# A change to a kernel

A Trainium2 kernel in raw Bass. Each change is traced through the code before it is run; then its result is given, and at the end why.

## The inputs

From the reference program:

~~~python
kernel_name = 'mk_gnn_resnorm_d2_gnn_r8_f34a00'
~~~

The reference program's inputs, by name, type and shape:

~~~text
x: float32 [3125, 1024]
src: int32 [50000]
dst: int32 [50000]
L0_gnn_W: float32 [1024, 1024]
L0_gnn_att_src: float32 [4, 256]
L0_gnn_att_dst: float32 [4, 256]
L0_gnn_bias: float32 [1024]
L1_gnn_rms_w: float32 [1024]
L1_gnn_W_down: float32 [1024, 256]
L1_gnn_Wl: float32 [256, 256]
L1_gnn_Wr: float32 [256, 256]
L1_gnn_att: float32 [4, 64]
L1_gnn_W_up: float32 [256, 1024]
~~~

## The kernel

This version passes the check below. Parts that the changes do not touch are left out, as marked.

~~~python
import concourse.bass as bass
from concourse import mybir
from contextlib import ExitStack
F32 = mybir.dt.float32
I32 = mybir.dt.int32
BF16 = mybir.dt.bfloat16
ALU = mybir.AluOpType
ACT = mybir.ActivationFunctionType
AX = mybir.AxisListType
P = 128
N, E, D, H, C = 3125, 50000, 1024, 4, 256
HID = 256
HD = HID // H
KD = D // P
KH = HID // P
NT = -(-N // P)
NP = NT * P
# ... lines 18 to 20 left out
NC = -(-E // P)
NCF = E // P
E_LAST = E - NCF * P
NB = 4
U = 4
LOWT = BF16
WN = 64
NW = -(-N // WN)
NWP = 2 * NT
T = -(-(NC + NW - 1) // (2 * U)) * 2 * U
MISS = 4096.0
TB = T // NB
NG = T // U
NGC = -(-NC // U)
RINGC = 64
# ... lines 36 to 42 stand in the diff
LN_EPS = 1e-5
RMS_EPS = 1e-6
DEN_EPS = 1e-16
POOL_HEADS = 3
PARTS = 3
W9 = 2 * H + 1
XLW = HID + H
XRW = HID + 2 * H
HS = HD + 2
def wait(eng, sem, value):
    if not isinstance(value, int) or value > 0:
        eng.wait_ge(sem, value)
class Chain:
    def __init__(self, eng, sem, per=0, base=0):
        self.eng, self.sem, self.per, self.base, self.k = eng, sem, per, base, 0
# ... lines 58 to 65 left out
    last = n + max(lag for lag, _ in stages)
    first = ahead + -ahead % ring
# ... lines 68 to 89 left out
def bc(ap, shape):
    return ap.to_broadcast(shape)
class StepTiles:
    def __init__(self, eng, dtab, name, steps=U, tiles=NT):
        self.eng, self.dtab, self.steps, self.tiles = eng, dtab, steps, tiles
        self.regs = [eng.alloc_register(f"{name}_d{j}") for j in range(steps)]
# ... lines 96 to 98 left out
class PoolGather:
    def __init__(self, pool, rows, bound):
        self.pool, self.bound, self.rows = pool, bound, rows
        pool.reg_mov(bound, rows - 1)
    def wait(self, sem, value):
        if isinstance(value, int) and value <= 0:
            return
        self.pool.wait_ge(sem, value)
        self.pool.reg_alu(self.bound, self.bound, self.rows - 1, ALU.min)
    def rows_of(self, out, table, idx):
        return self.pool.indirect_dma_start(out, None, table, bass.IndirectOffsetOnAxis(ap=idx, axis=0),
                                            bounds_check=self.bound, oob_is_err=False)
ROW = E // 125
EC = -(-E // P)
E_TAIL = E - (P - 1) * EC
KEYS = N
KEY_BLOCKS = E // KEYS
def order_edges(nc, sem, psum, dst, src, dst_t, src_t, bound, load_weights, arena,
                constants):
    assert KEY_BLOCKS * KEYS == E and ROW * 125 == E
    with ExitStack() as ph:
        def sb(name, shape, dt=F32):
            return ph.enter_context(nc.sbuf_tensor("order_" + name, shape, dt))
# ... lines 122 to 127 left out
        pair = sb("pair", [P, 2, EC], I32)
        dst_key = sb("dst_key", [P, EC])
        block_i, key, below, within_i, within = (arena[:, i * KEYS:(i + 1) * KEYS] for i in range(5))
# ... lines 131 to 197 left out
            def _(pe):
                pe.wait_ge(s_falls, 1)
                nc.tensor.matmul(psum[0:1, 0, 0:1], row_falls[:], one[:], start=True, stop=True).then_inc(s_falls, 1)
# ... lines 201 to 241 left out
def gnn_kernel(nc, x, src, dst, w0, att_s, att_d, bias, rms_w, w_down, wl, wr, att1, w_up, out):
    dst_t = nc.dram_tensor("dst_ordered", (E,), I32, kind="Internal").ap()
    src_t = nc.dram_tensor("src_ordered", (E,), I32, kind="Internal").ap()
# ... lines 245 to 250 stand in the diff
    xl_t = nc.dram_tensor("xl_table", (NP, XLW), F32, kind="Internal").ap()
    top = ExitStack()
    def sem(name):
        return top.enter_context(nc.semaphore(name))
    setup_sems = []
    def setup_sem(name):
        setup_sems.append(nc.alloc_semaphore(name=name))
        return setup_sems[-1]
    with top:
        def keep(name, shape, dt=F32):
            return top.enter_context(nc.sbuf_tensor(name, shape, dt))
        ident = keep("ident", [P, P])
        iotar = keep("iotar", [P, P])
        pidx = keep("pidx", [P, 1])
# ... lines 265 to 267 left out
        csrc = keep("csrc", [P, T], I32)
        isfirst = keep("isfirst", [P, T])
        tabs = keep("tabs", [P, T], I32)
        dtab, wtab, ctab, tick = tabs[0:1, :], tabs[32:33, :], tabs[64:65, :], tabs[96:97, :]
# ... lines 272 to 278 left out
        acc = keep("acc", [P, NT, D])
        zacc = keep("zacc", [P, NWP, W9])
        front = top.enter_context(ExitStack())
        w_sb = front.enter_context(nc.sbuf_tensor("w0_sb", [P, KD, D], F32))
# ... lines 283 to 294 stand in the diff
            w9f = w9[:].rearrange("p t n -> p (t n)")
            atts, attd = w9f[:, 0:D], w9f[:, D:2 * D]
# ... lines 297 to 299 left out
            GROUPS, COLS = 4, 32
            QUADS = [range(q, min(q + GROUPS, NPAIR)) for q in range(0, NPAIR, GROUPS)]
            aT = w9f[:, 0:len(QUADS) * 2 * P].rearrange("p (q n) -> p q n", q=len(QUADS))
            W_FIRST = 3
            HALF = 4 * GROUPS
# ... lines 305 to 357 left out
            s_csrc = setup_sem("s_csrc")
# ... lines 359 to 362 left out
            s_lt = setup_sem("s_ltst")
            s_tp = setup_sem("s_tp")
            s_tq = setup_sem("s_tq")
            s_wa = setup_sem("s_wa")
            s_xi = [setup_sem(f"s_xi{p}") for p in range(NPAIR)]
            s_tr = setup_sem("s_tr")
            s_xT = setup_sem("s_xT")
            s_am = setup_sem("s_am")
# ... lines 371 to 376 stand in the diff
                sp.dma_start(atts, att_s.rearrange("h c -> (h c)").partition_broadcast(P)).then_inc(s_att, 16)
                sp.dma_start(attd, att_d.rearrange("h c -> (h c)").partition_broadcast(P)).then_inc(s_att, 16)
                for k in range(KD):
                    sp.dma_start(w_sb[:, k, :], w0[k * P:(k + 1) * P, :]).then_inc(s_w[k >= W_FIRST], 16)
# ... lines 381 to 440 left out
            with nc.Block() as block:
                @block.gpsimd
                def _(pool):
                    pool.wait_ge(s_ct, 1)
                    pool.dma_start(edge_t.rearrange("(b p) n -> p b n", b=NB),
                                   ct[:].rearrange("p b f k -> p b (f k)")).then_inc(s_et, 16)
                    gather = PoolGather(pool, T, bound)
                    pool.wait_ge(s_ci, 1)
                    pool.wait_ge(s_et, 16)
# ... lines 450 to 455 stand in the diff
                    load_x(sp, range(2))
                    with nc.allow_non_contiguous_dma(reason="one word of each chunk"):
# ... lines 458 to 460 left out
                    first = sp.dma_start(dx[0:1, 0, 1:P + 2], dst[0:P + 1].rearrange("(a k) -> a k", a=1))
# ... lines 462 to 478 left out
                    sp.wait_ge(s_low, 1)
# ... lines 480 to 486 stand in the diff
                def _(act):
                    def evict(t):
                        act.wait_ge(s_tr, t + 1)
                        r = t % 2
                        nc.scalar.activation(acc[:, t, :], psum[:, 2 * r:2 * r + 2].rearrange("p b n -> p (b n)"),
                                             ACT.Copy).then_inc(s_xT, 1)
# ... lines 493 to 576 left out
                def _(dve):
# ... lines 578 to 631 left out
                                                        op0=ALU.mult, op1=ALU.add))
# ... lines 633 to 639 stand in the diff
                    for b in range(NB):
# ... lines 641 to 692 left out
        with ExitStack() as ph:
            def sb(name, shape, dt=F32):
                return ph.enter_context(nc.sbuf_tensor(name, shape, dt))
            xp_st = sb("xp_st", [P, 2, D])
            bias_bc = sb("bias_bc", [P, D])
            lt = sb("lt_bc", [P, GU, U, P], BF16)
# ... lines 699 to 705 stand in the diff
            cf, cb = (a[:].rearrange("p i j e -> p (i j e)").bitcast(F32)[0:H, 0:T + 1] for a in (low_bc, onehot_low))
            cin = sb("l0_cin", [TB, 2, NB, H])
            KEPT = 12
            v, sv, fw, bw = (acc[0:TB, KEPT + 2 * i:KEPT + 2 * i + 2, :].rearrange("p t (b h e) -> p (t b) h e", b=2, h=H)
                             for i in range(4))
            assert NB == 4 and KEPT + 8 < NU and GU * NU == NG
            s_bias = sem("p1_bias")
# ... lines 713 to 725 stand in the diff
            s_vd = sem("scan_v")
# ... lines 727 to 730 left out
            def pairs(eng, unit):
                for u in range(2):
                    unit(u, u, u)
                with eng.Fori(1, PICK_UNITS // 2) as pair:
                    for r in range(2):
                        unit(2 * pair + r, r, 0)
# ... lines 737 to 742 stand in the diff
                    def store_xp(u, s, m):
                        sp.wait_ge(s_xe, u + 1)
                        sp.dma_start(xp_t[bass.ds(u * P, P), :], xp_st[:, s, :]).then_inc(s_xs[s], 16)
                    pipelined(sp, NT - 1, [(0, store_xp)], 2, 2)
                    sp.wait_ge(s_xe, NT)
                    for i in range(2):
                        sp.dma_start(xp_t[(NT - 1) * P:(NT - 1) * P + WN, i * 512:(i + 1) * 512],
# ... lines 750 to 760 stand in the diff
                                      local_t[bass.ds(g * U, U), :].rearrange("j e -> (j e)").partition_broadcast(P))\
# ... lines 762 to 770 stand in the diff
                    clear(zacc[:].rearrange("p t n -> p (t n)"))
                    act.wait_ge(s_xp, NU)
# ... lines 773 to 797 left out
                def _(pe):
                    tiles = StepTiles(pe, dtab, "p1")
                    def look_up(g, i, s):
                        ds = tiles.load(g)
                        pe.wait_ge(s_ot, g + 1)
                        wait(pe, s_at, g - 1)
                        for j in range(U):
                            last = nc.tensor.matmul(
# ... lines 806 to 848 stand in the diff
                    pe.wait_ge(s_lg, NG)
# ... lines 850 to 894 left out
                @block.vector
# ... lines 896 to 906 stand in the diff
                                                ALU.is_equal).then_inc(s_ot, 1)
                    def reduce(g, i, s):
# ... lines 909 to 918 stand in the diff
                        last.then_inc(s_es, 1)
                        nc.vector.tensor_copy(w9[:, bass.ds(g * U, U), H:2 * H], at_dst[:, i, :, H:2 * H])
# ... lines 921 to 946 stand in the diff
                            dve.wait_ge(s_bias, 16)
                        dve.wait_ge(s_xp, u + 1)
# ... lines 949 to 984 stand in the diff
                    nc.vector.memset(cf, -BIG)
                    nc.vector.memset(cb, -BIG)
                    for b in range(NB):
                        dve.wait_ge(scan["t1"], b + 1)
# ... lines 989 to 1053 left out
        with ExitStack() as ph:
            def sb(name, shape, dt=F32):
                return ph.enter_context(nc.sbuf_tensor(name, shape, dt))
# ... lines 1057 to 1067 left out
                def _(pool):
                    nc.gpsimd.memset(acc[:, NU:NT, :], 0.0).then_inc(s_zero, 1)
                    gather = PoolGather(pool, N, bound)
                    for i in range(2):
                        gather.wait(s_xs[i], 16 * ((NT - 1) // 2))
                    gather.wait(s_last_xp, 32)
                    for i in range(T):
                        g, j = i // U, i % U
                        if i == 2 * U:
                            gather.wait(s_clr, 1)
                        gather.wait(s_mm, i - 3 * U + 1)
                        gather.rows_of(slots[g % 3][:, j, :], xp_t, isrc[:, i:i + 1]).then_inc(s_r[g % 3][j], 16)
                @block.scalar
                def _(act):
                    def weights(g, s, m):
                        s = s % 2
                        act.wait_ge(s_o, g + 1)
                        for j in range(U):
                            wait(act, s_mm, (g - 2) * U + j + 1)
                            for h in range(H):
                                last = nc.scalar.activation(wone[:, s, j, h, :], onehot[:, s, j, :], ACT.Copy,
                                                            scale=w9[:, bass.ds(g * U + j, 1), h:h + 1].rearrange("p a b -> p (a b)"))
                            last.then_inc(s_pa, 1)
                    pipelined(act, NG, [(0, weights)], 6, 6)
# ... lines 1092 to 1139 left out
                    group(NG, 0, NG // 2, False, True)
        front.close()
# ... lines 1142 to 1148 stand in the diff
                return ph.enter_context(nc.sbuf_tensor(name, shape, dt))
            zn = sb("zn", [P, NT, W9])
# ... lines 1151 to 1177 left out
            both = sb("both", [P, H])
# ... lines 1179 to 1190 left out
            with nc.Block() as block:
# ... lines 1192 to 1332 left out
                def _(dve):
# ... lines 1334 to 1399 left out
                    def self_logit(t, s, m):
# ... lines 1401 to 1411 left out
                        nc.vector.tensor_tensor(xrt[:, XLW:XRW], relu_part[:], both[:], ALU.add).then_inc(S["sf"], 1)
# ... lines 1413 to 1420 stand in the diff
        with ExitStack() as ph:
            def sb(name, shape, dt=F32):
                return ph.enter_context(nc.sbuf_tensor(name, shape, dt))
# ... lines 1424 to 1433 stand in the diff
            s_att = sem("q_att")
# ... lines 1435 to 1449 stand in the diff
                    gather = PoolGather(pool, N, bound)
                    for g in range(NGC + 2):
                        if g >= 2:
                            gather.wait(s_r[g % 2], 64 * (g // 2))
                            gather.wait(s_fetched, g - 2)
# ... lines 1455 to 1484 left out
                def _(act):
# ... lines 1486 to 1494 left out
                    def self_logits(g, s, m):
                        s2 = s % 2
                        act.wait_ge(s_pg, g + 1)
                        nc.scalar.activation(w9[:, bass.ds(g * U, U), 0:2 * H], psum[:, 4 * s2:4 * s2 + 4, HID:XRW],
# ... lines 1499 to 1509 stand in the diff
                    pipelined(act, NG, [(0, next_load), (LTR, self_logits)], 2 * LTR, LTR,
                              stops=[(n + LTR, lambda b=b: take_self(b)) for b, n in enumerate(PE_STOPS)])
                @block.tensor
                def _(pe):
                    tiles = StepTiles(pe, dtab, "q1")
                    chunks = StepTiles(pe, ctab, "q1_c", U, NGC * U)
                    slot = [pe.alloc_register(f"q1_slot{j}") for j in range(U)]
                    last_group = pe.alloc_register("q1_last")
                    group_of = pe.alloc_register("q1_last_bounded")
                    def group(g, s2, m):
# ... lines 1520 to 1523 left out
                        ss = [pe.snap(r, min_val=0, max_val=RINGC - 1) for r in slot]
                        pe.reg_alu(last_group, chunks.regs[U - 1], 2, ALU.logical_shift_right)
# ... lines 1526 to 1548 stand in the diff
                        for h in range(H):
# ... lines 1550 to 1552 left out
                        last.then_inc(scan["t1"], 1)
# ... lines 1554 to 1558 left out
                def _(dve):
                    def onehots(g, s, m):
                        dve.wait_ge(s_lt[s], 16 * m + 16)
                        wait(dve, s_pg, g - 1)
                        nc.vector.tensor_scalar(onehot_t[:, s % 2].rearrange("p j e -> p (j e)"),
                                                lt[:, s].rearrange("p j e -> p (j e)"), pidx[:], None,
                                                ALU.is_equal).then_inc(s_ot, 1)
# ... lines 1566 to 1594 left out
                    def join(b):
                        link(nc.vector.tensor_tensor(fw[:, b], fw[:, b], bw[:, b], ALU.max))
                        dve.wait_ge(scan["sv"], scan.base["sv"] + b + 1)
# ... lines 1598 to 1608 stand in the diff
                    pipelined(dve, NG, [(0, next_onehots), (1, reduce)], 4, LTR,
                              stops=[stop for b, n in enumerate(PE_STOPS) for stop in (
# ... lines 1611 to 1617 stand in the diff
        s_x1 = [sem(f"f_x1{i}") for i in range(2)]
        with ExitStack() as ph:
            def sb(name, shape, dt=F32):
                return ph.enter_context(nc.sbuf_tensor(name, shape, dt))
            U2 = 2 * U
# ... lines 1623 to 1630 left out
            def first_loads(sp):
# ... lines 1632 to 1634 left out
                for a in range(2):
                    sp.dma_start(xl_in[WN * a:WN * (a + 1)],
                                 xl_t[:, a * P:(a + 1) * P].rearrange("(w n) c -> n w c", n=WN)).then_inc(s_last[1], 16)
                for t in range(2):
                    sp.dma_start(x1_in[:, t, :], x1_t[t * P:(t + 1) * P, :]).then_inc(s_x1[t], 16)
            weigh_edges(nc, scan, "l1", psum, w9, ident, isfirst, rs_f, rs_b, lead, pen, any_f, any_b, [acc1, acc1_odd],
# ... lines 1641 to 1649 stand in the diff
            def sums_of(j):
                return (j, 0) if j < U2 - 1 else (SHARED, 2 * HS)
            with nc.Block() as block:
                @block.sync
                def _(sp):
                    def load(g, s, m):
                        if isinstance(g, int) and g < FIRST:
                            return
                        wait(sp, s_ma, (g - 2) * U2)
                        wait(sp, s_mp, g - 2)
                        load_rows(sp, g, s)
                    pipelined(sp, NG2, [(0, load)], 3, 3)
                @block.gpsimd
                def _(pool):
                    waits = PoolGather(pool, N, bound)
                    def weigh(g, s, m):
                        r, m3, s = s % 3, 2 * m + s // 3, s % 2
                        waits.wait(s_mm, (g - 1) * U2)
                        waits.wait(s_r[r], 16 * m3 + 16)
                        nc.gpsimd.tensor_tensor(
                            msg[:, s, :, 0:POOL_HEADS, 0:HD],
                            rows[:, r, :, 0:POOL_HEADS * HD].rearrange("p j (h c) -> p j h c", c=HD),
                            bc(w9[:, bass.ds(g * U2, U2), 0:POOL_HEADS].unsqueeze(3), [P, U2, POOL_HEADS, HD]),
                            ALU.mult).then_inc(s_mp, 1)
                    pipelined(pool, NG2, [(0, weigh)], 6, 6)
# ... lines 1675 to 1712 left out
                def _(dve):
# ... lines 1714 to 1736 left out
                    for j in range(U2):
# ... lines 1738 to 1743 stand in the diff
            total = sb("total9", [P, NWP, 2])
# ... lines 1745 to 1895 left out
def weigh_edges(nc, scan, tag, psum, w9, ident, isfirst, rs_f, rs_b, lead, pen, any_f, any_b, sums,
                first_rows, buffers, early, s_vd):
    with ExitStack() as ph:
        def sb(name, shape, dt=F32):
            return ph.enter_context(nc.sbuf_tensor(f"{tag}_{name}", shape, dt))
        v, sv, fw, bw = buffers
# ... lines 1902 to 1906 left out
            def _(sp):
                if first_rows[0] == "sync":
                    first_rows[1](sp)
            @block.gpsimd
            def _(pool):
                if first_rows[0] == "gpsimd":
                    first_rows[1](pool)
                for a in sums:
                    nc.gpsimd.memset(a, 0.0)
# ... lines 1916 to 2028 left out
~~~

## The check

Each version is built for the chip and then run in the instruction-level simulator with its race detector on. The run must end, and the outputs must be finite and agree with the reference within bounds. A version can fail by a data race, a semaphore race, a deadlock, NaN or inf, wrong values, a read of memory that it has not written, or a refusal by the build. The simulator fills memory that was never written with NaN and refuses most reads of bytes that still belong to an earlier tile.

## Change 1, to the kernel above

~~~diff
--- before.py
+++ after.py
@@ -36,7 +36,11 @@
 GU = 5
 NU = NG // GU
 LAG = 3
+PICKS = (2, 4)
 PICK_UNITS = NGC // GU
+PICKED = [q for q in range(PICK_UNITS * GU) if q % GU in PICKS]
+FETCHED = [q for q in range(NGC) if q not in PICKED]
+NPICK = len(PICKED)
 NO_DST = 8191
 BIG = 1e30
 SLOPE = 0.2
@@ -245,6 +249,7 @@
     edge_t = nc.dram_tensor("edge_table", (T, 4 * P), F32, kind="Internal").ap()
     local_t = nc.dram_tensor("local_dst", (T, P), BF16, kind="Internal").ap()
     low_t = nc.dram_tensor("src_low", (T, P), BF16, kind="Internal").ap()
+    as_t = nc.dram_tensor("a_src_table", (NP, H), F32, kind="Internal").ap()
     xp_t = nc.dram_tensor("xp_table", ((NT - 1) * P + WN, D), F32, kind="Internal").ap()
     x1_t = nc.dram_tensor("x1_table", (NP, D), F32, kind="Internal").ap()
     xe_t = nc.dram_tensor("edge_rows", (NG, P, U * XLW), F32, kind="Internal").ap()
@@ -283,12 +288,27 @@
         ga = front.enter_context(nc.sbuf_tensor("ga", [P, NGC * U, H], F32))
         nt0 = front.enter_context(nc.sbuf_tensor("nt0", [P, NT, PARTS, 2 * H], BF16))
         as0 = front.enter_context(nc.sbuf_tensor("as0", [P, NT, PARTS, H], BF16))
-        chi = front.enter_context(nc.sbuf_tensor("chi", [P, NGC, U], F32))
+        chi = front.enter_context(nc.sbuf_tensor("chi", [P, NPICK, U], F32))
         xT_all = acc[:].rearrange("p t (k n) -> p t k n", k=KD)
         bound = nc.gpsimd.alloc_register("row_bound")
         psum = top.enter_context(nc.psum_tensor("banks", [P, 8, 512], F32))
         s_xp = sem("p1_xp")
+        s_ga = [sem(f"p1_ga{i}") for i in range(2)]
+        s_fetched = sem("p1_fetched")
+        EARLY = 1
         FIRST_K = 4
+        def fetch_sources(pool, turns):
+            gather = PoolGather(pool, N, bound)
+            for p in turns:
+                if p >= 2:
+                    gather.wait(s_ga[p % 2], 64 * (p // 2))
+                    q = FETCHED[p - 2]
+                    gather.wait(s_fetched, q)
+                    nc.gpsimd.memset(tick[:, q:q + 1], 0).then_inc(s_fetched, 2 if q + 1 in PICKED else 1)
+                if p < len(FETCHED):
+                    for c in range(FETCHED[p] * U, (FETCHED[p] + 1) * U):
+                        gather.rows_of(ga[:, c, :], as_t, csrc[:, c:c + 1]).then_inc(s_ga[p % 2], 16)
+            return gather
         with ExitStack() as ph:
             def sb(name, shape, dt=F32):
                 return ph.enter_context(nc.sbuf_tensor(name, shape, dt))
@@ -371,6 +391,7 @@
             s_ac = setup_sem("s_ac")
             s_at = setup_sem("s_at")
             s_all = setup_sem("s_all")
+            s_as = setup_sem("s_as")
             s_low = setup_sem("s_low")
             s_lowst = setup_sem("s_lowst")
             def load_weights(sp):
@@ -450,6 +471,9 @@
                     for b in range(NB):
                         gather.rows_of(st[:, b, :, :].rearrange("p f k -> p (f k)"), edge_t, cii[:, b:b + 1])\
                               .then_inc(s_st, 16)
+                    pool.wait_ge(s_csrc, 1)
+                    pool.wait_ge(s_as, 32)
+                    fetch_sources(pool, range(EARLY))
                 @block.sync
                 def _(sp):
                     sp.wait_ge(s_pad, 4)
@@ -480,7 +504,13 @@
                     sp.dma_start(low_t.rearrange("(b p) n -> p b n", b=NB), low16).then_inc(s_lowst, 16)
                     sp.wait_ge(s_l16, 1)
                     sp.dma_start(local_t.rearrange("(b p) n -> p b n", b=NB), lrow16).then_inc(s_lt, 16)
+                    as_rows = as_t.rearrange("(t p) h -> p t h", p=P)
+                    with nc.allow_non_contiguous_dma(reason="four words a node"):
+                        for i, tiles in enumerate((slice(0, HALF), slice(HALF, NT))):
+                            sp.wait_ge(s_all, i + 1)
+                            sp.dma_start(as_rows[:, tiles, :], a_all[:, tiles, 0:H]).then_inc(s_as, 16)
                     sp.wait_ge(s_et, 16)
+                    sp.wait_ge(s_as, 32)
                     sp.wait_ge(s_lt, 16)
                     sp.wait_ge(s_lowst, 16)
                 @block.scalar
@@ -633,7 +663,9 @@
                     link(nc.vector.scalar_tensor_tensor(out=toff[:], in0=toff[:], scalar=float(WN), in1=dneg[:],
                                                         op0=ALU.mult, op1=ALU.add))
                     dve.wait_ge(s_cs, 1)
-                    nc.vector.tensor_copy(chi[:].rearrange("p q j -> p (q j)"), psum[:, 5, 0:NGC * U])
+                    for n, i in enumerate(PICKS):
+                        nc.vector.tensor_copy(chi[:, n::2, :], psum[:, 5, 0:PICK_UNITS * GU * U]
+                                              .rearrange("p (q j) -> p q j", j=GU * U)[:, :, i * U:(i + 1) * U])
                     nc.vector.tensor_copy(csrc[:], psum[:, 7, 0:T]).then_inc(s_csrc, 1)
                     dve.wait_ge(s_lowst, 16)
                     dve.wait_ge(s_st, 16 * NB)
@@ -699,7 +731,7 @@
             onehot_t = sb("onehot_t", [P, 2, U, P], BF16)
             at_dst = sb("at_dst", [P, GU, U, 2 * H])
             esum = sb("esum", [P, 2, U, H])
-            low_bc = sb("low_bc", [P, GU, U, P], BF16)
+            low_bc = sb("low_bc", [P, 2, U, P], BF16)
             onehot_low = sb("onehot_low", [P, 2, U, P], BF16)
             onehot_hi = sb("onehot_hi", [P, 2, U, NT])
             picked = sb("picked", [P, U, NT, H])
@@ -713,13 +745,13 @@
             s_xe = sem("p1_xe")
             s_xs = [sem(f"p1_xs{i}") for i in range(2)]
             s_lt = [sem(f"p1_lt{i}") for i in range(GU)]
+            s_low = [sem(f"p1_low{i}") for i in range(2)]
             s_ot = sem("p1_ot")
             s_pg = sem("p1_pg")
             s_at = sem("p1_at")
             s_es = sem("p1_es")
             s_lg = sem("p1_lg")
             s_hl = sem("p1_onehot_low")
-            s_hh = sem("p1_onehot_hi")
             s_hp = sem("p1_looked_up")
             s_hm = sem("p1_chosen")
             s_hd = sem("p1_picked")
@@ -737,6 +769,9 @@
                 for u in range(2 * (PICK_UNITS // 2), NU):
                     unit(u, u % 2, u)
             with nc.Block() as block:
+                @block.gpsimd
+                def _(pool):
+                    fetch_sources(pool, range(EARLY, len(FETCHED) + 2))
                 @block.sync
                 def _(sp):
                     sp.dma_start(bias_bc[:], bias.partition_broadcast(P)).then_inc(s_bias, 16)
@@ -750,11 +785,11 @@
                                      xp_st[WN * i:WN * (i + 1), 0, 0:512]).then_inc(s_last_xp, 16)
                 @block.scalar
                 def _(act):
-                    def load_low(q, i):
-                        wait(act, s_hl, q - (GU - 1))
-                        act.dma_start(low_bc[:, i].rearrange("p j e -> p (j e)"),
-                                      low_t[bass.ds(q * U, U), :].rearrange("j e -> (j e)").partition_broadcast(P))\
-                           .then_inc(s_lt[i], 16)
+                    def load_low(u, n):
+                        wait(act, s_hl, 2 * u + n - 1)
+                        act.dma_start(low_bc[:, n].rearrange("p j e -> p (j e)"),
+                                      low_t[bass.ds((GU * u + PICKS[n]) * U, U), :].rearrange("j e -> (j e)")
+                                      .partition_broadcast(P)).then_inc(s_low[n], 16)
                     def load_lt(g, i):
                         wait(act, s_ot, g - (GU - 1))
                         act.dma_start(lt[:, i].rearrange("p j e -> p (j e)"),
@@ -762,9 +797,9 @@
                            .then_inc(s_lt[i], 16)
                     def unit(u, r, static):
                         for i in range(GU):
+                            if i % 2 == 0 and i // 2 < 2 and static < PICK_UNITS:
+                                load_low(u, i // 2)
                             load_lt(GU * u + i, i)
-                            if GU * static + i < NGC:
-                                load_low(GU * u + i, i)
                     pairs(act, unit)
                     def clear(sums):
                         nc.scalar.activation(sums, bc(pidx[:], [P, sums.shape[1]]), ACT.Copy, scale=0.0)
@@ -806,43 +841,41 @@
                                 psum[:, 4 + s, j * PARTS * 2 * H:(j + 1) * PARTS * 2 * H], onehot_t[:, s, j, :],
                                 nt0[:, bass.ds(ds[j], 1)].rearrange("p a k n -> p (a k n)"), start=True, stop=True)
                         last.then_inc(s_pg, 1)
-                    def look_up_sources(q, s):
-                        pe.wait_ge(s_hl, q + 1)
-                        wait(pe, s_hm, q - 1)
+                    def look_up_sources(u, n):
+                        pe.wait_ge(s_hl, 2 * u + n + 1)
+                        wait(pe, s_hm, 2 * u + n)
                         for j in range(U):
                             for k in range(PARTS):
-                                last = nc.tensor.matmul(psum[:, 6 + s, j * NT * H:(j + 1) * NT * H], onehot_low[:, s, j, :],
+                                last = nc.tensor.matmul(psum[:, 6, j * NT * H:(j + 1) * NT * H], onehot_low[:, n, j, :],
                                                         as0[:, :, k, :], start=(k == 0), stop=(k == PARTS - 1))
                         last.then_inc(s_hp, 1)
-                    def halves(u, r, n0, n1):
-                        if n0 == 0:
+                    def products(u, r, k0, k1):
+                        if k0 == 0:
                             wait(pe, s_xe, u - 1)
-                        for n in range(n0, n1):
-                            k, i = divmod(n, 2)
-                            if isinstance(u, int) and u == NT - 1:
+                        for k in range(k0, k1):
+                            for i in range(2):
+                                if isinstance(u, int) and u == NT - 1:
+                                    last = nc.tensor.matmul(
+                                        psum[WN * i:WN * (i + 1), 2 * r], xT_all[:, u, k, 0:WN],
+                                        w_sb[:, k, i * 512:(i + 1) * 512], start=(k == 0), stop=(k == KD - 1))
+                                    continue
                                 last = nc.tensor.matmul(
-                                    psum[WN * i:WN * (i + 1), 2 * r], xT_all[:, u, k, 0:WN],
+                                    psum[:, 2 * r + i], xT_all[:, u, k, :],
                                     w_sb[:, k, i * 512:(i + 1) * 512], start=(k == 0), stop=(k == KD - 1))
-                                continue
-                            last = nc.tensor.matmul(
-                                psum[:, 2 * r + i], xT_all[:, u, k, :],
-                                w_sb[:, k, i * 512:(i + 1) * 512], start=(k == 0), stop=(k == KD - 1))
-                        if n1 == 2 * KD:
+                        if k1 == KD:
                             last.then_inc(s_xp, 1)
-                    def products(u, r, k0, k1):
-                        halves(u, r, 2 * k0, 2 * k1)
                     for k in range(FIRST_K, KD):
                         for i in range(2):
                             last = nc.tensor.matmul(psum[:, i], xT_all[:, 0, k, :], w_sb[:, k, i * 512:(i + 1) * 512],
                                                     start=False, stop=(k == KD - 1))
                     last.then_inc(s_xp, 1)
-                    SLICES = ((0, 3), (3, 6), (6, 9), (9, 12), (12, 16))
+                    SLICES = ((0, 2), (2, 4), (4, 6), (6, 7), (7, 8))
                     def unit(u, r, static):
-                        for i, (n0, n1) in enumerate(SLICES):
+                        for i, (k0, k1) in enumerate(SLICES):
                             look_up(GU * u + i, i, (GU * r + i) % 2)
-                            if GU * static + i < NGC:
-                                look_up_sources(GU * u + i, (GU * r + i) % 2)
-                            halves(u + 1, 1 - r, n0, n1)
+                            if i in (1, 3) and static < PICK_UNITS:
+                                look_up_sources(u, i // 2)
+                            products(u + 1, 1 - r, k0, k1)
                     for u in range(NU):
                         unit(u, u % 2, u)
                     products(23, 1, 0, 2)
@@ -896,11 +929,10 @@
                 def _(dve):
                     nc.vector.tensor_copy(w9[:, :, 2 * H], isfirst[:])
                     chunks = StepTiles(dve, ctab, "p1_c", U, NGC * U)
-                    def loaded(i, m):
-                        both = m + 1 if not isinstance(m, int) else min(m + 1, -(-(NGC - i) // GU))
-                        return 16 * (m + 1) + 16 * both
+                    last_group = dve.alloc_register("p1_last")
+                    group_of = dve.alloc_register("p1_last_bounded")
                     def onehots(g, i, s, m):
-                        dve.wait_ge(s_lt[i], loaded(i, m))
+                        dve.wait_ge(s_lt[i], 16 * m + 16)
                         wait(dve, s_pg, g - 1)
                         nc.vector.tensor_scalar(onehot_t[:, s].rearrange("p j e -> p (j e)"),
                                                 lt[:, i].rearrange("p j e -> p (j e)"), pidx[:], None,
@@ -909,10 +941,13 @@
                         dve.wait_ge(s_pg, g + 1)
                         pv = psum[:, 4 + s, 0:U * PARTS * 2 * H].rearrange("p (j k n) -> p j n k", k=PARTS, n=2 * H)
                         nc.vector.tensor_reduce(out=at_dst[:, i], in_=pv, op=ALU.add, axis=AX.X).then_inc(s_at, 1)
-                    def logits(g, i, s):
+                    def logits(g, i, s, picks):
                         cs = chunks.load(g)
+                        dve.reg_alu(last_group, chunks.regs[U - 1], 2, ALU.logical_shift_right)
+                        dve.reg_alu(group_of, last_group, 0, ALU.max)
                         dve.wait_ge(s_at, g + 1)
-                        dve.wait_ge(s_hd, min(g + 1, NGC) if isinstance(g, int) else g + 1)
+                        wait(dve, s_hd, picks)
+                        dve.wait_ge(s_fetched, dve.snap(group_of, min_val=0, max_val=NGC - 1) + 1)
                         for j in range(U):
                             last = nc.vector.tensor_tensor(esum[:, s, j], at_dst[:, i, j, 0:H],
                                                            ga[:, bass.ds(cs[j], 1), :].rearrange("p a n -> p (a n)"), ALU.add)
@@ -921,26 +956,24 @@
                         dve.wait_ge(s_es, g + 1)
                         nc.vector.scalar_tensor_tensor(out=w9[:, bass.ds(g * U, U), 0:H], in0=esum[:, s], scalar=SLOPE,
                                                        in1=esum[:, s], op0=ALU.mult, op1=ALU.max).then_inc(s_lg, 1)
-                    def compare_sources(q, i, s, m):
-                        dve.wait_ge(s_lt[i], loaded(i, m))
-                        wait(dve, s_hp, q - 1)
-                        nc.vector.tensor_scalar(onehot_low[:, s].rearrange("p j e -> p (j e)"),
-                                                low_bc[:, i].rearrange("p j e -> p (j e)"), pidx[:], None,
+                    def compare_sources(u, n):
+                        dve.wait_ge(s_low[n], 16 * u + 16)
+                        wait(dve, s_hp, 2 * u + n - 1)
+                        nc.vector.tensor_scalar(onehot_low[:, n].rearrange("p j e -> p (j e)"),
+                                                low_bc[:, n].rearrange("p j e -> p (j e)"), pidx[:], None,
                                                 ALU.is_equal).then_inc(s_hl, 1)
                         nc.vector.tensor_tensor(
-                            onehot_hi[:, s], bc(iotar[:, 0:NT].unsqueeze(1), [P, U, NT]),
-                            bc(chi[:, bass.ds(q, 1), :].rearrange("p a j -> p (a j)").unsqueeze(2), [P, U, NT]),
-                            ALU.is_equal).then_inc(s_hh, 1)
-                    def pick_sources(q, s):
-                        dve.wait_ge(s_hh, q + 1)
-                        wait(dve, s_hd, q)
-                        dve.wait_ge(s_hp, q + 1)
+                            onehot_hi[:, n], bc(iotar[:, 0:NT].unsqueeze(1), [P, U, NT]),
+                            bc(chi[:, bass.ds(2 * u + n, 1), :].rearrange("p a j -> p (a j)").unsqueeze(2), [P, U, NT]),
+                            ALU.is_equal)
+                    def pick_sources(u, n):
+                        dve.wait_ge(s_hp, 2 * u + n + 1)
                         nc.vector.tensor_tensor(
-                            picked[:], psum[:, 6 + s, 0:U * NT * H].rearrange("p (j t h) -> p j t h", j=U, t=NT),
-                            bc(onehot_hi[:, s].unsqueeze(3), [P, U, NT, H]), ALU.mult).then_inc(s_hm, 1)
-                        dve.wait_ge(s_hm, q + 1)
+                            picked[:], psum[:, 6, 0:U * NT * H].rearrange("p (j t h) -> p j t h", j=U, t=NT),
+                            bc(onehot_hi[:, n].unsqueeze(3), [P, U, NT, H]), ALU.mult).then_inc(s_hm, 1)
+                        dve.wait_ge(s_hm, 2 * u + n + 1)
                         nc.vector.tensor_reduce(
-                            out=ga[:, bass.ds(q * U, U), :],
+                            out=ga[:, bass.ds((GU * u + PICKS[n]) * U, U), :],
                             in_=picked[:].rearrange("p j t h -> p j h t"), op=ALU.add, axis=AX.X).then_inc(s_hd, 1)
                     def evict_xp(u, r, m):
                         if isinstance(u, int) and u == 0:
@@ -949,36 +982,41 @@
                         wait(dve, s_xs[r], 16 * m)
                         nc.vector.tensor_tensor(xp_st[:, r], psum[:, 2 * r:2 * r + 2].rearrange("p a b -> p (a b)"),
                                                 bias_bc[:], ALU.add).then_inc(s_xe, 1)
-                    def turn(u, r, i, static):
-                        g, first, last = GU * u + i, GU * static + i, static == NU
-                        s, s1 = (GU * r + i) % 2, (GU * r + i - 1) % 2
+                    def turn(u, r, i, static, first=False, last=False):
+                        g = GU * u + i
                         if not last:
-                            onehots(g, i, s, u)
-                        if first < NGC:
-                            compare_sources(g, i, s, u)
-                        if first >= 1 and not (last and i > 0):
-                            reduce(g - 1, (i - 1) % GU, s1)
-                        if 1 <= first <= NGC:
-                            pick_sources(g - 1, s1)
-                        if first >= 1 + LAG:
-                            logits(g - 1 - LAG, (i - 1 - LAG) % GU, (GU * r + i - 1 - LAG) % 2)
+                            onehots(g, i, (GU * r + i) % 2, u)
+                        if not (first and g < 1) and not (last and i > 0):
+                            reduce(g - 1, (i - 1) % GU, (GU * r + i - 1) % 2)
+                        if not (first and g < 1 + LAG):
+                            k = i - 1 - LAG
+                            done = 2 * (u if k >= 0 else u - 1) + sum(k % GU >= i for i in PICKS)
+                            if static:
+                                done = min(done, NPICK)
+                            logits(g - 1 - LAG, k % GU, (GU * r + k) % 2, done)
                     def unit(u, r, static):
                         m = u // 2 if isinstance(u, int) else None
                         for i in range(GU):
-                            turn(u, r, i, static)
+                            turn(u, r, i, isinstance(u, int), isinstance(u, int) and u == 0)
+                            if i in (0, 2) and static < PICK_UNITS:
+                                compare_sources(u, i // 2)
+                            if i == 0 and static <= PICK_UNITS and not (isinstance(u, int) and u == 0):
+                                pick_sources(u - 1, 1)
                             if i == 1:
                                 evict_xp(u, r, LOOP[0] if m is None else m)
+                            if i == 3 and static < PICK_UNITS:
+                                pick_sources(u, 0)
                     LOOP = [None]
                     for u in range(2):
                         unit(u, u, u)
                     with dve.Fori(1, PICK_UNITS // 2) as pair:
                         LOOP[0] = pair
                         for r in range(2):
-                            unit(2 * pair + r, r, 2)
+                            unit(2 * pair + r, r, 0)
                     for u in range(2 * (PICK_UNITS // 2), NU):
                         unit(u, u % 2, u)
                     for i in range(LAG + 1):
-                        turn(NU, NU % 2, i, NU)
+                        turn(NU, NU % 2, i, True, last=True)
                         if i == 1:
                             evict_xp(NU, NU % 2, NU // 2)
                     link = Chain(dve, scan["chain"])
@@ -1142,7 +1180,7 @@
         accf = acc[:].rearrange("p t n -> p (t n)")
         xr = accf[:, 0:NT * XRW].rearrange("p (t n) -> p t n", n=XRW)
         SUMS = NWP * 2 * HS
-        SUMS0 = 4 * NB * H * P
+        SUMS0 = NWP * P
         acc1, acc1_odd = (accf[:, SUMS0 + i * SUMS:SUMS0 + (i + 1) * SUMS].rearrange("p (w h n) -> p w h n", w=NWP, h=2) for i in range(2))
         with ExitStack() as ph:
             def sb(name, shape, dt=F32):
@@ -1413,8 +1451,9 @@
                     pipelined(dve, NT, [(3, factors), (2, combine), (2, prepare), (4, scale_h), (6, self_logit), (3, rms)],
                               AHEAD, 6)
         SCAN = NB * H * P
-        v, sv, fw, bw = (accf[0:TB, i * SCAN:(i + 1) * SCAN].rearrange("p (b h e) -> p b h e", b=NB, h=H) for i in range(4))
-        assert 4 * SCAN <= NT * D - RINGC * XLW
+        scan_rows = top.enter_context(ExitStack())
+        scan_buf = scan_rows.enter_context(nc.sbuf_tensor("scan_buf", [P, 4 * SCAN], F32))
+        v, sv, fw, bw = (scan_buf[0:TB, i * SCAN:(i + 1) * SCAN].rearrange("p (b h e) -> p b h e", b=NB, h=H) for i in range(4))
         s_vd = sem("l1_scan_v")
         EARLY_BLOCKS = NB - 1
         block_end = [-(-TB * (b + 1) // U) for b in range(EARLY_BLOCKS)]
@@ -1424,10 +1463,9 @@
             LTR = 4
             att_bc = sb("att_bc6", [P, HID])
             lt = sb("lt6", [P, LTR, U, P], BF16)
-            onehot_t = sb("onehot_t6", [P, 2, U, P], BF16)
+            onehot_t = sb("onehot_t6", [P, 2, U, P])
             assert NT * D - RINGC * XLW >= NT * XRW
             rows = accf[:, NT * D - RINGC * XLW:NT * D].rearrange("p (c n) -> p c n", n=XLW)
-            xr_parts = sb("xr_parts", [P, NT, PARTS, XRW], BF16)
             prod = sb("prod6", [P, 2, U, HID])
             part = sb("part6", [P, 2, U, H])
             att_relu = sb("att_relu6", [P, HID])
@@ -1435,15 +1473,10 @@
             s_lt = [sem(f"q_lt{i}") for i in range(LTR)]
             s_r = [sem(f"q_r{i}") for i in range(2)]
             s_xe = [sem(f"q_xe{i}") for i in range(4)]
-            s_fetched, s_ot, s_pg, s_pr, s_sc, s_pd, s_pt, s_lg, s_cast, s_sub = (
-                sem("q_" + n) for n in "fetched ot pg pr sc pd pt lg cast sub".split())
+            s_fetched, s_ot, s_pg, s_pr, s_sc, s_pd, s_pt, s_lg = (
+                sem("q_" + n) for n in "fetched ot pg pr sc pd pt lg".split())
             PE_STOPS = [n + 3 + -(n + 3) % 4 for n in block_end]
             OLDEST = (NW - 1) // U
-            PIECES = ((0, 3), (3, 8), (8, 16), (16, NT))
-            NPC = len(PIECES)
-            casts = sorted(((p, k) for p in range(NPC) for k in range(PARTS)), key=lambda c: (c[0] + c[1], -c[1]))
-            subs = sorted(((p, k) for p in range(NPC) for k in range(PARTS - 1)), key=lambda c: (c[0] + c[1], -c[1]))
-            ready = [casts.index((p, PARTS - 1)) + 1 for p in range(NPC)]
             with nc.Block() as block:
                 @block.gpsimd
                 def _(pool):
@@ -1499,11 +1532,6 @@
                                              ACT.Copy).then_inc(s_sc, 1)
                     for g in range(LTR):
                         load(g, g, 0)
-                    for p, k in casts:
-                        t0, t1 = PIECES[p]
-                        if k:
-                            act.wait_ge(s_sub, subs.index((p, k - 1)) + 1)
-                        nc.scalar.activation(xr_parts[:, t0:t1, k, :], xr[:, t0:t1, :], ACT.Copy).then_inc(s_cast, 1)
                     def take_self(b):
                         act.wait_ge(scan["t1"], scan.base["t1"] + b + 1)
                         nc.scalar.activation(sv[:, b].rearrange("p (k h) e -> p k (h e)", k=2), psum[0:TB, 2:4, 0:2 * P], ACT.Copy).then_inc(scan["sv"], 1)
@@ -1526,23 +1554,17 @@
                         pe.reg_alu(group_of, last_group, 0, ALU.max)
                         done = pe.snap(group_of, min_val=0, max_val=NGC - 1) + 1
                         pe.wait_ge(s_ot, g + 1)
-                        if isinstance(g, int):
-                            for p, (t0, t1) in enumerate(PIECES):
-                                if t0 * 2 // U == g:
-                                    pe.wait_ge(s_cast, ready[p])
                         wait(pe, s_pd, g - 1)
                         for j in range(U):
-                            for k in range(PARTS):
-                                nc.tensor.matmul(psum[:, 4 * s2 + j, 0:XRW], onehot_t[:, s2, j, :],
-                                                 xr_parts[:, bass.ds(ds[j], 1), k, :].rearrange("p a n -> p (a n)"),
-                                                 start=(k == 0), stop=False)
+                            nc.tensor.matmul(psum[:, 4 * s2 + j, 0:XRW], onehot_t[:, s2, j, :],
+                                             xr[:, bass.ds(ds[j], 1), :].rearrange("p a n -> p (a n)"),
+                                             start=True, stop=False)
                         pe.wait_ge(s_fetched, done)
                         for j in range(U):
                             last = nc.tensor.matmul(psum[:, 4 * s2 + j, 0:XLW], ident[:],
                                                     rows[:, bass.ds(ss[j], 1), :].rearrange("p a n -> p (a n)"),
                                                     start=False, stop=True)
                         last.then_inc(s_pg, 1)
-                    assert 2 * PIECES[-1][0] // U < 12
                     def transpose_logits(b):
                         pe.wait_ge(s_lg, block_end[b])
                         pe.wait_ge(s_pd, PE_STOPS[b] - 1)
@@ -1598,11 +1620,6 @@
                         link(nc.vector.tensor_tensor(fw[:, b], fw[:, b], sv[:, b], ALU.max))
                     for g in range(2):
                         onehots(g, g, 0)
-                    for p, k in subs:
-                        t0, t1 = PIECES[p]
-                        dve.wait_ge(s_cast, casts.index((p, k)) + 1)
-                        nc.vector.tensor_tensor(xr[:, t0:t1, :], xr[:, t0:t1, :], xr_parts[:, t0:t1, k, :], ALU.subtract)\
-                          .then_inc(s_sub, 1)
                     dve.wait_ge(s_att, 16)
                     nc.vector.tensor_scalar(att_relu[:], att_bc[:], 1.0 - SLOPE, None, ALU.mult).then_inc(s_pr, 1)
                     dve.wait_ge(s_pr, 1)
@@ -1611,7 +1628,7 @@
                                   (n, lambda b=b: take_logits(b)), (n + 4, lambda b=b: scan_heads(b, 0)),
                                   (n + 8, lambda b=b: scan_heads(b, 2)), (n + 12, lambda b=b: join(b)))])
         wu = accf[:, SUMS0 + 2 * SUMS:][:, 0:KH * D].rearrange("p (k n) -> p k n", k=KH)
-        xl_in = top.enter_context(nc.sbuf_tensor("xl_in", [P, NWP, P], F32))
+        xl_in = accf[:, 0:NWP * P].rearrange("p (w n) -> p w n", n=P)
         x1_in = accf[:, NT * D - 2 * D:].rearrange("p (s n) -> p s n", s=2)
         assert SUMS0 + 2 * SUMS + KH * D <= NT * D - 2 * D
         s_last = [sem("f_" + n) for n in ("wu", "xl")]
@@ -1641,9 +1658,10 @@
                         ("sync", first_loads), (v, sv, fw, bw), EARLY_BLOCKS, s_vd)
             U4 = 2 * U2
             assert NG2 % 2 == 1
-            onehot = accf[:, 0:2 * U4 * WN].rearrange("p (s j n) -> p s j n", s=2, j=U4)
-            assert 2 * U4 * WN <= SUMS0
-            msg = sb("msg8", [P, 2, U2, H, HS])
+            N_ONEHOT, N_MSG = 2 * U4 * WN, 2 * U2 * H * HS
+            onehot = scan_buf[:, 0:N_ONEHOT].rearrange("p (s j n) -> p s j n", s=2, j=U4)
+            msg = scan_buf[:, N_ONEHOT:N_ONEHOT + N_MSG].rearrange("p (s j h n) -> p s j h n", s=2, j=U2, h=H)
+            assert N_ONEHOT + N_MSG <= 4 * SCAN
             s_o, s_mp, s_ma, s_mm, s_acc = (sem("r_" + n) for n in "o mp ma mm acc".split())
             SHARED = 3
             nodes_row = psum[:, U2 - 1, 0:WN]
@@ -1738,6 +1756,7 @@
                         add_step((NG2 - 1) * U2 + j, j, last_windows[j])
                     dve.wait_ge(s_acc, T)
                     nc.vector.tensor_tensor(acc1[:, :, :, HD:HS], acc1[:, :, :, HD:HS], acc1_odd[:, :, :, HD:HS], ALU.add)
+        scan_rows.close()
         with ExitStack() as ph:
             def sb(name, shape, dt=F32):
                 return ph.enter_context(nc.sbuf_tensor(name, shape, dt))
~~~

### Trace

1. Hunks in order.
- Constants: PICKS, PICKED, FETCHED, NPICK. New DRAM `as_t` [3200,4].
- `chi` shrinks to NPICK. Top semaphores `s_ga[2]` and `s_fetched` are added, with `fetch_sources` on Pool writing `ga` and `tick`.
- Setup: `s_as`, two stores of `a_all` into `as_t`, an early fetch turn, and a new `chi` copy from bank 5.
- Phase 1: `low_bc` has 2 slots, `s_low[2]` is added and `s_hh` removed. A Pool block is added; ACT loads, PE lookups (bank 6 only) and DVE turns change.
- `SUMS0` becomes NWP*P. `scan_buf` holds v/sv/fw/bw, then `onehot` and `msg`. `onehot_t6` becomes F32, `xr_parts` with `s_cast`/`s_sub` goes, and `xl_in` moves into `accf`.

2. Constants. N=3125 gives NT=25; NC=391, NW=49, T=440, NG=110, NGC=98, NU=22, PICK_UNITS=19. PICKED has 38 groups and FETCHED 60, with 95, 96 and 97 at the end.

3. Do the fetch counts hold? `gather.wait(s_fetched, q)` precedes each tick. q=0 goes 0→1. q=1 waits 1 and adds 2→3, covering picked 2. q=3 waits 3→5; q=5 waits 5. At the end 95→96→97→98. Before each turn the value equals q, so every increment is ordered. On `s_ga[p%2]`, turn p waits 64*(p//2) before four more gathers of 16, so only one batch per semaphore is in flight. p=60 and p=61 wait 64*30, and each parity has 30 batches. The early call issues p=0; the second starts at p=1. The counts are consistent.

4. `.then_inc(s_fetched, 2 ...)` is on a Pool memset. The Trainium skill's overview lists compute semaphores as incremented by 1. That may describe the usual unit or a builder rule; no printed line settles it. It remains a build risk.

5. `as_t`: SP waits `s_all` at 1 and 2 and stores tiles 0:16 and 16:25. Pool waits `s_as` 32, the full count of both DMAs, before gathering, as the Trainium skill's DMA page requires. SP waits 32 too, before `a_all` can go. The writers of `a_all` and `s_all` are left out. The early gather's `csrc`, `ga` and `as_t` outlive the block, and `s_ga` is not a setup semaphore. `wait_ge(s_csrc, 1)` covers the index. The values in `csrc` for padding edges past 50000 are also left out; an out-of-bounds index would leave `ga` unwritten.

6. `chi`: 19*5*4=380 columns viewed as 19 by 20; PICKS 2 and 4 take columns 8:12 and 16:20. `chi[2u+n]` is thus group 5u+PICKS[n], as `compare_sources` reads it. The copy precedes the `csrc` copy that carries the increment.

7. ACT slots. `load_low(u,n)` waits `s_hl` ≥ 2u+n-1, meaning compare (u-1,n) finished. `s_low[n]` has one DMA per unit, and `16 * u + 16` matches. `lt` alone now uses `s_lt[i]`: `16 * m + 16` with m=u fits. The loop covers u=2..17; u=18 is static and below 19; 19..21 load no low rows on ACT, PE or DVE.

8. PE bank 6. `wait(pe, s_hm, 2 * u + n)` means the previous multiply has read the bank. The columns are 4*100=400, within one bank; each j finishes its three parts before the next start. `look_up` uses banks 4 and 5, products 0 to 3. Operand `onehot_low[n]` waits `s_hl` 2u+n+1, and its rewrite waits `s_hp` ≥ 2u+n-1, the earlier use. SLICES cover k 0..8, and the increment at k1==KD remains.

9. Is `onehot_hi` read before its write lands, now that `s_hh` is gone? DVE writes it after the `s_hl` instruction, so `s_hl` alone does not cover it. The Trainium skill's VectorE page warns that a same-engine read after write is not safe by itself. For pick (u,0): compare runs at turn (u,0); the next `onehots` increments `s_ot` at (u,1); PE `look_up(5u+1)` waits for it before `look_up_sources(u,0)`, which raises the `s_hp` awaited by the pick. Thus the later FIFO instruction's completion stands between. For (u,1) the same chain runs through turn (u,3).

10. `picked` reuse without the old `s_hd` wait: pick (u,0) at turn 3 is behind `s_ot` of turn 1, issued after pick (u-1,1). Pick (u,1) at (u+1,0) follows `reduce(5u+4)`, whose `s_pg` comes from a lookup awaiting `onehots(5u+4)`, issued after pick (u,0). Both reuses are ordered, and `s_hm` still separates the multiply from its reduction.

11. Does `logits` read `ga` too early? At i=4, k=0: g=5u, done=2u. At i=3, k=-1: g=5u-1, done=2u, and pick (u-1,1) ran at i=0. At i=1, g=5u-3, done=2u-1, from turn (u-1,3). The tail clamps to 38. The `s_fetched` bound is last chunk >> 2 plus one, at most 98. For q=2 the required 3 is reached by the step of 2.

12. Cycle test at u=1. DVE (1,0) needs `s_hp` 2, from PE (0,3). That needs `s_hl` 2 from DVE (0,2) and `s_hm` 1 from DVE (0,3), which needs `s_hp` 1 from PE (0,1). `products(2)` waits `s_xe` 1 from DVE (0,1). Pool waits only on its DMAs and itself. At u=19 the last pick (18,1) waits `s_hp` 38. No cycle appears.

13. `cf` and `cb`: 2*4*128 BF16 gives 512 F32, and 441 are used. The last low load was consumed by compare (18,1), and the last `onehot_low` read by `s_hp` 38.

14. `accf`: `xl_in` 0..6400, sums 6400..13000 and 13000..19600, `wu` ..21648, `x1_in` 23552..25600: disjoint. `xr` occupies 0..6600 and overlaps `acc1`, but the sums are cleared in `weigh_edges`, after the q block. `rows` start at 8960, clear of `xr`.

15. The removed casts: `xr` comes from the earlier block and is no longer rewritten in this one, so no wait is owed. Both matmul operands are F32; each j owns a bank, with start on 0:264 and accumulation on 0:260. Early scans write `scan_buf`, not `xr`.

16. `scan_buf` is 32768 bytes. In q, 39600 goes against 32768+2048. In the edge block, 25600+16896 goes. During `weigh_edges` it exceeds `xl_in` by 7168; the temporaries are left out. `onehot`+`msg` is 2048+4224=6272 ≤ 8192, used after the scan block. The early blocks of the fresh v and sv are filled by the take functions; the left-out writers of msg's last columns already served a fresh tile.

17. Weighing. No ordering, count or range fault was found. The riskiest access is the DVE read of `onehot_hi` without `s_hh`; `pe.wait_ge(s_ot, g + 1)` ahead of `look_up_sources` closes it. Left over are the increment of 2, padding indices and an unseen space total. A pass is forecast.

Verdict before the run: it passes the check (chance of passing: 77 in 100).

### Result

The version passed the check. It also gave the right result on a Trainium2 chip.

## Why change 1 passed

A near version failed with a data race:

~~~text
RaceCondition: Single-core race (core 0)
WRITE(acc) without proper synchronization with prior op READ(acc) which is PE instruction #5237, but this WRITE is only synchronized with PE instructions through #5233.
Prior Instruction I-23043 :  PE Matmult out=[dt.float32@banks_set+3584:[[4096, 128], [1, 264]]] in=[dt.float32@acc_set:R[PE_tmp_23041][[25600, 128], [1, 264]], dt.float32@onehot_t6_set+896:[[1024, 128], [1, 128]]] start_tensor_calc=True stop_tensor_calc=False tile_size=(128, 128) tile_position=(0, 0) 
[cut]
~~~

From that version to this one (the hunks that bear on the fault; 4 others are left out):

~~~diff
--- before.py
+++ after.py
@@ -1452,6 +1452,7 @@
                               AHEAD, 6)
         SCAN = NB * H * P
-        v, sv, fw, bw = (accf[0:TB, i * SCAN:(i + 1) * SCAN].rearrange("p (b h e) -> p b h e", b=NB, h=H) for i in range(4))
-        assert 4 * SCAN <= NT * D - RINGC * XLW
+        scan_rows = top.enter_context(ExitStack())
+        scan_buf = scan_rows.enter_context(nc.sbuf_tensor("scan_buf", [P, 4 * SCAN], F32))
+        v, sv, fw, bw = (scan_buf[0:TB, i * SCAN:(i + 1) * SCAN].rearrange("p (b h e) -> p b h e", b=NB, h=H) for i in range(4))
         s_vd = sem("l1_scan_v")
         EARLY_BLOCKS = NB - 1
~~~

The riskiest place is the q block. `group` used to multiply by `xr_parts`, and it now reads `xr[:, bass.ds(ds[j], 1), :]` straight from `accf`, columns 0 to 6600. While later groups still run, `take_logits`, `take_self` and `scan_heads` work on v, sv, fw and bw. What keeps the two apart is `scan_buf = scan_rows.enter_context(nc.sbuf_tensor("scan_buf", [P, 4 * SCAN], F32))`.

The near version cut those four buffers from `accf[0:TB, i * SCAN:(i + 1) * SCAN]`, columns 0 to 8192 on 110 partitions, over every column of `xr`. Its message names PE instruction #5237 reading `acc_set`, 264 wide, into `banks_set+3584` with `onehot_t6_set+896`. That is bank 7, slot 1, j=3: the `xr` lookup. The unordered WRITE(acc) is not named; likely it is an early scan or take write.

In the kernel before the change the overlap was harmless, because the matmuls read `xr_parts`, guarded by `pe.wait_ge(s_cast, ready[p])` and `assert 2 * PIECES[-1][0] // U < 12`.

The rule, from the message, is that a write must be ordered after earlier reads of those bytes. Dropping `xr_parts` and moving `xl_in` and `msg` likely pays for the new buffer.

The trace in hindsight. The forecast was right. Step 15 decided it: "Early scans write `scan_buf`, not `xr`" is exactly what separates this version from the near one, and step 14 recounts the `accf` ranges correctly. The final step nevertheless ranked the `onehot_hi` read as riskiest; the near run points to `xr` instead. Steps 4, 5 and 16 rested on unsettled or left-out matter: the memset increment of 2, the padding indices in `csrc`, and the space total beside the `weigh_edges` temporaries. The pass settles that the build takes the increment and the space, and that the `csrc` values did no harm on these inputs; the chip's right result covers that run too.

To carry over. When a change removes a staged copy and lets an engine read the source directly, list every buffer that shares the source's bytes, and check that none is written until the last of the new, longer-lived reads.
